# A change to a kernel

A Trainium2 kernel in raw Bass. Each change is traced through the code before it is run; then its result is given, and at the end why.

## The inputs

From the reference program:

~~~python
kernel_name = 'mk_gps_d1_gnn_r8_bf3e38'
~~~

The reference program's inputs, by name, type and shape:

~~~text
x: float32 [1250, 768]
src: int32 [21250]
dst: int32 [21250]
L0_gnn_norm_g: float32 [768]
L0_gnn_norm_b: float32 [768]
L0_gnn_W1: float32 [768, 768]
L0_gnn_a_src1: float32 [4, 192]
L0_gnn_a_dst1: float32 [4, 192]
L0_gnn_b1: float32 [768]
L0_gnn_W2: float32 [768, 192]
L0_gnn_a_src2: float32 [2, 96]
L0_gnn_a_dst2: float32 [2, 96]
L0_gnn_b2: float32 [192]
L0_gnn_Wu: float32 [960, 768]
L0_gnn_bu: float32 [768]
L0_mix_qkv_w: float32 [768, 2304]
L0_mix_qkv_b: float32 [2304]
L0_mix_proj_w: float32 [768, 768]
L0_mix_proj_b: float32 [768]
L0_mix_fc1_w: float32 [768, 3072]
L0_mix_fc1_b: float32 [3072]
L0_mix_fc2_w: float32 [3072, 768]
L0_mix_fc2_b: float32 [768]
L0_mix_ln1_w: float32 [768]
L0_mix_ln1_b: float32 [768]
L0_mix_ln2_w: float32 [768]
L0_mix_ln2_b: float32 [768]
L0_ffn_router_w: float32 [4, 768]
L0_ffn_router_b: float32 [4]
L0_ffn_w1: float32 [4, 768, 1536]
L0_ffn_b1: float32 [4, 1536]
L0_ffn_w2: float32 [4, 1536, 768]
L0_ffn_b2: float32 [4, 768]
L0_ffn_ln_g: float32 [768]
L0_ffn_ln_b: float32 [768]
~~~

## The kernel

This version passes the check below. Parts that the changes do not touch are left out, as marked.

~~~python
from contextlib import ExitStack
import concourse.bass as bass
from concourse import mybir
N = 1250
D = 768
TP = 125
NT = N // TP
CH = 418
NCH = 3
NS = CH * NCH
CHUNKS = ((0, 416), (416, 416), (832, 418))
CP = 416
P = 128
# ... lines 14 to 57 left out
NV1 = sum(k for _, k in VROWS)
NV2 = sum(k for _, k in VROWS2)
# ... lines 60 to 85 left out
JOB0 = [NCH * n for n in BEFORE]
# ... lines 87 to 90 left out
STEPS1, STEPS = NT * H1, NT * (H1 + H2)
QJOBS = NCH * KT
# ... lines 93 to 95 left out
def up_order(group):
    if group == 0:
        return [(b, c) for c in range(NCH) for b in range(SIZES[group])]
    if seven(group):
        return [(0, 0), (1, 1), (0, 2), (1, 0), (0, 1), (1, 2)]
    return [(b, c) for b in range(SIZES[group]) for c in range(NCH)]
# ... lines 102 to 112 left out
def chunk_of(t):
    last = (t + 1) * TP - 1
    return max(c for c, (a, n) in enumerate(CHUNKS) if a <= last)
# ... lines 116 to 135 left out
def gps_layer(nc, A, out):
    ctx = ExitStack()
    with ctx:
# ... lines 139 to 164 left out
        follow("pool_first", ("zsel_ok", 1), ("z_zero", 4), ("s_split", 2 * PAIRS[-1]))
# ... lines 166 to 174 left out
        def at(name, value):
            return sem(name), value + kept.get(name, (name, 0))[1]
        def sb(name, shape, dt, stack=ctx):
            return stack.enter_context(nc.sbuf_tensor(name, shape, dt))
# ... lines 179 to 187 left out
        xq_d = dram("xq_d", (2, P, HW, CP), fp32)
# ... lines 189 to 191 left out
        ident = sb("ident", [P, P], fp32)
# ... lines 193 to 201 left out
        S = sb("S", [TP, NT, 8], fp32)
# ... lines 203 to 223 left out
        def area(*groups):
            made, size = {}, 0
            widest = []
            for g in groups:
                n = sum(_bytes(s, d) for _, s, d in g)
# ... lines 229 to 238 left out
        RZ = area([("zsel", [P, KT, P], f32r)], [("spare", [P, D], fp32)])
        zsel = RZ["zsel"]
        def pages(tag, ks):
            return [(f"{tag}_{h}{k}", page, f32r) for k in ks for h in ("hi", "lo")]
        RX = area([("X_hi", [P, KT, N], f32r), ("X_lo", [P, KT, N], f32r)],
# ... lines 244 to 247 left out
                  [(f"md{q}_", [TP, N], fp32) for q in range(2)] + [(f"PT{q}_", [TP, N], fp32) for q in range(2)]
                  + [("G2_", [TP, NT, H2, C2 + 1], fp32), ("ssb2_", [TP, H2, N], fp32), ("rr0_", [TP, N], fp32)],
                  [("X2", [TP, NT - EARLY, D], fp32)] + [(f"cen{q}", [TP, D], fp32) for q in range(2)])
        RT = area([("TOK", [TP, NT, D], fp32)],
# ... lines 252 to 257 left out
        RM = area([("iota", [TP, NS], fp16), ("D1z", [TP, TP], fp16), ("identb", [TP, TP], bf16), ("Zs", [TP, 2 * CH + TP], bf16)]
# ... lines 259 to 263 left out
                  + [(f"S1h{q}_", [TP, NS], bf16) for q in range(RING)] + [(f"D1h{q}_", [TP, TP], bf16) for q in range(RING)]
# ... lines 265 to 272 left out
                  + [(f"T_{k}", [P, HW, CP], f32r) for k in ("hi1", "lo1", "hi2")],
                  [(f"h{k}{b}_", [P, N], f32r) for b in range(2) for k in ("h", "l")] + [("tr0_", [P, CH], fp32)]
                  + [(f"h{k}", [P, N], f32r) for k in ("h2", "l2", "h3")])
        RW = area(pages("wu", range(KT)),
                  [(f"sm{q}", [TP, N], fp32) for q in range(3)] + [("ssb", [TP, H1, N], fp32)],
                  [(f"sm{q}_", [TP, N], fp32) for q in range(3)] + [("out2_0", [TP, H2 * C2], fp32), ("out2_1", [TP, H2 * C2], fp32),
# ... lines 279 to 283 left out
                  + [(f"T_{k}", [P, HW, CP], f32r) for k in ("lo2", "hi3", "lo3")] + [("cp0", [P, CP], fp32)],
# ... lines 285 to 287 left out
                  + [("T_lo2_", [P, HW, CP], f32r), ("qs0", [P, HW, CP], fp32), ("qs1", [P, HW, CP], fp32)],
                  pages("dw___", range(2)) + [("b2r___", [TP, D], fp32), ("tr1___", [P, CH], fp32), ("tr2___", [P, CH], fp32)]
                  + [("xq0", [P, HW, CP], fp32), ("xq1", [P, HW, CP], fp32)])
# ... lines 291 to 305 left out
        X_hi, X_lo, TOK, G, TK = RX["X_hi"], RX["X_lo"], RT["TOK"], RT["G"], RT["TK"]
# ... lines 307 to 316 left out
        cp = [RW["cp0"][:], RZ["spare"][:, 0:CP]]
        ln_g, ln_b = RW["b2r"][:], RZ["spare"][0:TP, :]
        def quarter(r, d):
            return [X_[:, HW * r:HW * r + HW, CHUNKS[d][0]:CHUNKS[d][0] + CP] for X_ in (X_hi, X_lo)]
# ... lines 321 to 323 left out
        X = [(X_hi[:, k, :], X_lo[:, k, :]) for k in range(KT)]
        pa = ctx.enter_context(nc.psum_tensor("pa", [P, 4, 512], fp32))
        pb = ctx.enter_context(nc.psum_tensor("pb", [P, 4, 512], fp32))
# ... lines 327 to 348 left out
        def sums(i):
            return (pa[:, 3, :], pb[:, 0 if i < STEPS1 else 3, :])[i % 2]
        def early_sums(s):
            return pb[0:TP, s, :]
        def apply_banks(r):
            return ((pb[:, 2, :], pb[:, 3, :]), (pa[:, 0, :], pa[:, 3, :]))[r % 2]
        def project_slot(t):
            return (pb[0:TP, 0:2, 0:HD2], pa[0:TP, 1:3, 0:HD2])[t % 2]
        def q_slot(r):
            return (r - QLAST + 2) % QRING
        def down_slot(group, t):
            if group == LASTS[0]:
                return wide(pa, t % 2)
            return wide((pa, pa, pb, pb)[t % 4], t % 2)
# ... lines 363 to 366 left out
        def edge_sums(t):
            return pb if t == 1 else pa
        def graph_slot(u):
            return wide(pa if u >= NT - XFIRST - 1 and (u - NT + XFIRST) % 2 else pb, 0)
        def out2_bank(t):
            return (pb[0:C2, 2, :], pa[0:C2, 0, :])[t == NT - 1]
        def layer_bank(t):
            return (pb[0:TP, 1, :], pa[0:TP, 3, :])[t == NT - 1]
# ... lines 375 to 382 left out
        def _(sp):
# ... lines 384 to 597 left out
        def _(pe):
# ... lines 599 to 609 left out
            def six_transposes(bank4, bank2, src):
                for m in range(KT):
                    last = nc.tensor.transpose(six(bank4, bank2, m), src[:, m * P:(m + 1) * P], ident[0:TP, 0:TP])
# ... lines 613 to 617 left out
            for k in range(2):
                last = nc.tensor.matmul(pb[0:NT, 2, k * P:k * P + NEP], RM["cmm"][:, k, :], ident[0:NEP, 0:NEP], start=True, stop=True)
            last.then_inc(sem("e_bb"), 1)
            pe.wait_ge(*at("s_f", 1))
            for v in range(2):
                for half in range(2):
                    last = nc.tensor.transpose(pb[0:TP, 1, (2 * v + half) * EW:(2 * v + half) * EW + NEP],
                                               RM["ef"][:, v, half * TP:(half + 1) * TP], ident[0:NEP, 0:NEP])
# ... lines 626 to 628 left out
            nc.tensor.transpose(pb[:, 0, 0:NV1], vst[0:NV1, 0:P], ident[0:NV1, 0:NV1])
            nc.tensor.transpose(pb[:, 0, P:P + NV2], vst[0:NV2, P:2 * P], ident[0:NV2, 0:NV2])
            nc.tensor.transpose(pb[0:C2, 0, 2 * P:2 * P + 2], vst[0:2, 2 * P:2 * P + C2], ident[0:2, 0:2]).then_inc(sem("v_tr"), 1)
            pe.wait_ge(*at("e_bc", 1))
            nc.tensor.matmul(pb[0:1, 3, 0:NT], RM["bc"][:, 0:1], ident[0:NT, 0:NT], start=True, stop=True)
            nc.tensor.matmul(pb[0:1, 3, 16:16 + NT], RM["bc"][:, 2:3], ident[0:NT, 0:NT], start=True, stop=True)
# ... lines 635 to 642 left out
            def edge_counts(t):
# ... lines 644 to 648 left out
                for c in range(NCH):
# ... lines 650 to 655 left out
                with pe.Fori(0, turns[t][0]) as p:
                    for q in range(RING):
                        pe.wait_ge(*at(f"oh{q}", p + turns[t][1] + 1 if t else p + 1))
                        for c in range(NCH):
                            last = nc.tensor.matmul(acc[0:TP, c, 0:CH], RM[f"D1h{q}"][:], RM[f"S1h{q}"][:, c * CH:(c + 1) * CH],
                                                    start=False, stop=True, skip_group_check=True)
                        last.then_inc(sem(f"oh_used{q}"), 1)
                nc.tensor.matmul(acc[0:TP, NCH - 1, 0:2], RM["D1z"][:], RM["iota"][:, 0:2], start=False, stop=True,
                                 skip_group_check=True).then_inc(sem("e_acc"), 1)
            def x_transposes(u):
                pe.wait_ge(*at("ln_xn", u + 1))
                if u:
                    pe.wait_ge(*at("x_ev", u))
                else:
                    pe.wait_ge(*at("e_sb", XFIRST))
                six_transposes(pb[:, 3, :], pb[:, 2, :], TOK[:, u, :]).then_inc(sem("x_tr"), 1)
            def graph_product(u, between=lambda k: None):
                pe.wait_ge(*at("x_lo", u + 1))
                if u == NT - XFIRST - 1:
                    pe.wait_ge(*at("e_sb", NT))
                if u:
                    pe.wait_ge(*at("wt_ev", u if u < NT - XFIRST - 1 else u - 1))
                token_tile(graph_slot(u), u, X, wu, [PG_WU + k for k in range(KT)], between).then_inc(sem("wt_mm"), 1)
            def constant_row():
                pe.wait_ge(*at("c0_w", KT))
                for c in range(2):
                    last = nc.tensor.matmul(pa[0:TP, 2 + c, 0:HD2], ones[:, 0:TP], RE["c0w"][:, c * HD2:(c + 1) * HD2], start=True, stop=True)
                last.then_inc(sem("c0_mm"), 1)
            pe.wait_ge(*at("bnd", 1))
            pe.wait_ge(*at("c_const", 4))
            turns_of(0)
            for t in range(NT):
                edge_counts(t)
                for u in x_tiles(t):
                    x_transposes(u)
                    if u:
                        graph_product(u - 1, lambda k: {1: turns_of, 3: turns_before}.get(k, lambda n: None)(t + 1))
                    else:
                        turns_of(t + 1)
                        turns_before(t + 1)
            for u in range(NT - XFIRST, NT):
                x_transposes(u)
                if u == NT - XFIRST:
                    pe.wait_ge(*at("e_sb", NT))
                graph_product(u - 1)
            graph_product(NT - 1)
            def spread_columns(bank, scores, heads):
                for h in range(heads):
                    last = nc.tensor.transpose(bank[:, h * TP:(h + 1) * TP], scores[:, h:h + 1].broadcast_to([TP, TP]), ident[0:TP, 0:TP])
                return last
            def half_tile(n, used=0):
                c, t = unit(n)
                cols, bank = columns(t), pb[0:TP, 2 + n % 2, 0:HD2]
                for k, ((xh_, xl_), (wh_, wl_)) in enumerate(zip(X, w1)):
                    if n == 0:
                        pe.wait_ge(*at("bw_split", PG_W1 + k + 1))
                    for q, (x_, w_) in enumerate(((xh_, wh_), (xh_, wl_), (xl_, wh_))):
                        last = nc.tensor.matmul(bank, x_[:, cols], w_[:, c * HD2:(c + 1) * HD2],
                                                start=(k == 0 and q == 0), stop=(k == KT - 1 and q == 2))
                    if k < used:
                        last.then_inc(sem("x_used"), 1)
                last.then_inc(sem("g_mm"), 1)
            def spread(n):
                pe.wait_ge(*at("g_s", n + 1))
                if n >= 2:
                    pe.wait_ge(*at("ssb_ev", n - 1))
                c, t = unit(n)
                spread_columns(pb[0:TP, n % 2, :], S[:, t, 2 * c:2 * c + 2], 2).then_inc(sem("ssb_mm"), 1)
            pe.wait_ge(*at("x_ev", NT))
            for n in range(2 * NT):
                if n >= 2:
                    pe.wait_ge(*at("g_ev", n - 1))
                half_tile(n, used=2 if n == 2 * NT - 1 else 0)
                if n == 0:
                    constant_row()
                if n == 1:
                    pe.wait_ge(*at("wt_ev", NT))
# ... lines 733 to 741 stand in the diff
                        last = nc.tensor.transpose(pa[0:TP, q, (j - a) * TP:(j - a + 1) * TP], sm[i % 3][:, columns(j)], ident[0:TP, 0:TP])
                    last.then_inc(sem("at_tr"), 1)
            def weights_back_part(s, part):
                i = STEPS1 + s
                if part:
                    pe.wait_ge(*at("at_ex", i + 1))
                    nc.tensor.transpose(pb[0:TP, 2 + s, 0:TP], sm[i % 3][:, columns(NT - 1)], ident[0:TP, 0:TP]).then_inc(sem(f"tb{s}"), 1)
                    return
                pe.wait_ge(*at(f"xa{s}", 1))
                for q, (a, b) in enumerate(GROUPS):
                    pe.wait_ge(*at("at_ev" if q else "at_e0", 2 * (i - 1) + q if q else i))
                    for j in range(a, min(b, NT - 1)):
                        last = nc.tensor.transpose(pa[0:TP, q, (j - a) * TP:(j - a + 1) * TP], sm[i % 3][:, columns(j)], ident[0:TP, 0:TP])
                    last.then_inc(sem("at_tr"), 1)
            def gather_part(s, part, between=lambda j: None):
                i = STEPS1 + s
                if part:
                    pe.wait_ge(*at(f"ev{s}", 1))
                    j = NT - 1
                    nc.tensor.matmul(early_sums(s)[:, P:P + C2 + 1], RX[f"PT{i % 2}"][:, columns(j)], RX["G2"][:, j, s, :], start=True, stop=True,
                                     skip_group_check=True).then_inc(sem("at_o"), 1)
                    return
                pe.wait_ge(*at("at_e0", i + 1))
                pe.wait_ge(*at("at_ev", 2 * i + 2))
                pe.wait_ge(*at("at_n", STEPS1))
                pe.wait_ge(*at("ssb2_ev", NT - 1))
                for j in range(NT - 1):
                    between(j)
                    nc.tensor.matmul(early_sums(s)[:, 0:C2 + 1], RX[f"PT{i % 2}"][:, columns(j)], RX["G2"][:, j, s, :],
                                     start=(j == 0), stop=(j == NT - 2), skip_group_check=True)
            def gather(i, between=lambda j: None):
                layer, t, h = step_of(i)
                pe.wait_ge(*at("at_e0", i + 1))
                pe.wait_ge(*at("at_ev", 2 * i + 2))
                if i >= 2:
                    pe.wait_ge(*at("at_n", i - 1))
                n = C1 + 1 if layer == 1 else C2 + 1
                for j in range(NT):
                    between(j)
                    rows = G[:, j, h, :] if layer == 1 else RX["G2"][:, j, h, :]
# ... lines 782 to 787 stand in the diff
                    pe.wait_ge(*at("o1_lo", t))
                six_transposes(pb[:, 2, :], pb[:, 3, :], RX[f"out1_{t % 2}"][:]).then_inc(sem("o1_tr"), 1)
            def last_back(part):
                t = NT - 1
                pe.wait_ge(*at("at_n", H1 * (t + 1) - 1 + part))
                if part == 0:
                    pe.wait_ge(*at("o1_lo", t))
                for m in blocks_of(part):
                    last = nc.tensor.transpose(six(pb[:, 2, :], pb[:, 3, :], m), RX[f"out1_{t % 2}"][:, m * P:(m + 1) * P], ident[0:TP, 0:TP])
                last.then_inc(sem("o1_tr"), 1)
            def second_layer(t):
                pe.wait_ge(*at("o1_lo", t + 1))
                pe.wait_ge(*at("bw_split", PG_W2 + 2))
                if t:
                    pe.wait_ge(*at("ssb2_ev", t))
                layer_products(t, range(KT)).then_inc(sem("h2_mm"), 1)
            def layer_products(t, blocks):
                for m in blocks:
                    for x_, n in ((RX["o1h"], 2 * C1), (RX["o1l"], C1)):
                        last = nc.tensor.matmul(layer_bank(t)[:, 0:n], x_[:, m, 0:TP], RE[f"w2c{m // 4}"][:, m % 4, 0:n],
                                                start=(m == 0 and n == 2 * C1), stop=(m == KT - 1), skip_group_check=True)
                return last
            def spread2(t):
                pe.wait_ge(*at("g2_s", t + 1))
                pe.wait_ge(*at("h2_ev", t + 1))
                spread_columns(layer_bank(t), S2[:, t, :], H2).then_inc(sem("ssb2_mm"), 1)
            def out2_back(t):
                pe.wait_ge(*at("at_n", STEPS1 + H2 * (t + 1)))
                if 0 < t < NT - 1:
                    pe.wait_ge(*at("o2_lo", t))
                for g in range(H2):
                    last = nc.tensor.transpose(out2_bank(t)[:, g * P:g * P + TP], RW[f"out2_{t % 2}"][:, g * C2:(g + 1) * C2], ident[0:TP, 0:TP])
                last.then_inc(sem("o2_tr"), 1)
            def out2_wu(t):
                pe.wait_ge(*at("o2_lo", t + 1))
                pe.wait_ge(*at("bw_split", PG_WB + H2))
                if t:
                    pe.wait_ge(*at("xg_ev", t))
                for g in range(H2):
                    xh_, xl_ = RW[f"o2h{t % 2}"], RW[f"o2l{t % 2}"]
                    for n, (x_, w_) in enumerate(((xh_, wbp[g][0]), (xh_, wbp[g][1]), (xl_, wbp[g][0]))):
                        for c in range(2):
                            last = nc.tensor.matmul(pb[0:TP, c, 0:HD2], x_[:, g, 0:TP], w_[:, c * HD2:(c + 1) * HD2],
                                                    start=(g == 0 and n == 0), stop=(g == H2 - 1 and n == 2))
                last.then_inc(sem("wb_mm"), 1)
            pe.wait_ge(*at("g_one", 1))
            weights_back(0)
            spread(2 * NT - 1)
            weights_back(1)
            gather(0)
            pe.wait_ge(*at("ssb_ev", 2 * NT))
            gather(1)
            for i in range(2, STEPS1):
                every(i, 10, H1, spread2)
                weights_back(i)
                if i == STEPS1 - 1:
                    second_layer(NT - 2)
                    gather(i - 1, lambda j: spread2(NT - 2) if j == NT // 2 else None)
                elif i > 2:
                    gather(i - 1)
                every(i, 5, H1, out1_back)
                if i < STEPS1 - 1:
                    every(i, 7, H1, second_layer)
            gather(STEPS1 - 1, lambda j: last_back(0) if j == NT // 2 else None)
            weights_back_part(0, 0)
            last_back(1)
            pe.wait_ge(*at("o1_lo", NT))
            layer_products(NT - 1, blocks_of(0))
            pe.wait_ge(*at("o1_lo", NT + 1))
            layer_products(NT - 1, blocks_of(1)).then_inc(sem("h2_mm"), 1)
            pe.wait_ge(*at("g2_one", 1))
            gather_part(0, 0, lambda j: spread2(NT - 1) if j == NT // 2 else None)
            weights_back_part(1, 0)
            weights_back_part(0, 1)
# ... lines 862 to 872 stand in the diff
                every(i - STEPS1, 6, H2, out2_wu)
            def mix_back(t):
                pe.wait_ge(*at("xs_a", t + 1))
                if t:
                    pe.wait_ge(*at("xm_ev", t))
                six_transposes(pa[:, 1, :], pa[:, 2, :], normed(t)[:]).then_inc(sem("xm_tr"), 1)
            def kv_product(n):
                g, t = divmod(n, NT)
                pe.wait_ge(*at("k_ok", n + 1))
                for m in range(3):
                    last = nc.tensor.matmul(pa[:, 3 if g == 0 else 0, m * (P + 2):(m + 1) * (P + 2)], RT[f"kt{n % 2}"][:, m * P:(m + 1) * P],
                                            RT[f"vt{n % 2}"][:, m, :], start=(t == 0 and m == 0), stop=(t == NT - 1), skip_group_check=True)
                last.then_inc(sem("kvp"), 1)
            gather(STEPS - 1)
            mix_back(0)
            out2_back(NT - 2)
            out2_wu(NT - 3)
            out2_back(NT - 1)
            mix_back(1)
            out2_wu(NT - 2)
            for n in range(2 * NT):
                g, t = divmod(n, NT)
                if g == 0:
                    pe.wait_ge(*at("xm_lo", t + 1))
                if n == 1:
                    pe.wait_ge(*at("xg_ev", NT))
                if n >= 2:
                    pe.wait_ge(*at("kv_ev", n - 1))
                token_tile(wide(pb, (n + 1) % 2), t, X, kvw[g], [kv_page(g, k) for k in range(KT)]).then_inc(sem("kv_mm"), 1)
                if n == 0:
                    out2_wu(NT - 1)
                if n:
                    kv_product(n - 1)
                if n + 2 < NT:
                    mix_back(n + 2)
            def q_job(r):
                c, m = divmod(r, KT)
                o, w = CHUNKS[c]
                if r >= 2:
                    pe.wait_ge(*at("q_e", r - 1))
                for kk in range(KT):
                    if r == 0:
                        pe.wait_ge(*at("bw_split", PG_Q + kk + 1))
                    (wh_, wl_), (xh_, xl_) = wq[kk], X[kk]
                    for n, (w_, x_) in enumerate(((wh_, xh_), (wh_, xl_), (wl_, xh_))):
                        last = nc.tensor.matmul(pb[:, r % 2, 0:w], w_[:, m * P:(m + 1) * P], x_[:, o:o + w],
                                                start=(kk == 0 and n == 0), stop=(kk == KT - 1 and n == 2))
                last.then_inc(sem("qg_mm"), 1)
            def q_parts(r):
                w = CHUNKS[r // KT][1]
                return RT[f"q_hi{q_slot(r)}"][:, 0:w], RT[f"q_lo{q_slot(r)}"][:, 0:w]
            def q_sum(r):
                c, m = divmod(r, KT)
                w = CHUNKS[c][1]
                qh, ql = q_parts(r)
                pe.wait_ge(*at("q_lo", r + 1))
                for n, (w_, x_) in enumerate(((RE["kd_hi"], qh), (RE["kd_hi"], ql), (RE["kd_lo"], qh))):
                    last = nc.tensor.matmul(pa[0:NHEAD, 1 + c % 2, 0:w], w_[:, m, :], x_, start=(m == 0 and n == 0), stop=(m == KT - 1 and n == 2))
                last.then_inc(sem("q_den"), 1)
            def q_apply(r):
                c, m = divmod(r, KT)
                w = CHUNKS[c][1]
                qh, ql = q_parts(r)
                num, den = apply_banks(r)
                if r >= 2:
# ... lines 938 to 946 stand in the diff
            pe.wait_ge(*at("kv_ev", 2 * NT))
            q_job(0)
            kv_product(2 * NT - 1)
            for r in range(1, QRING + 1):
                q_job(r)
                if r == 3:
                    pe.wait_ge(*at("mats", 1))
                    q_sum(0)
                if r >= 3:
                    q_sum(r - 2)
            for r in range(QLAST):
                q_apply(r)
                if r + QRING + 1 < QJOBS:
                    q_job(r + QRING + 1)
                if r + QRING - 1 < QJOBS:
                    q_sum(r + QRING - 1)
            def project(t):
                pe.wait_ge(*at("att", KT * (chunk_of(t) + 1)))
                if t == 0:
                    pe.wait_ge(*at("q_e", QJOBS))
                if t == 1:
                    pe.wait_ge(*at("z_ok", NCH))
                if t >= 2:
                    pe.wait_ge(*at("l_x1", t - 1))
                token_tile(project_slot(t), t, X, wp, [PG_PJ + k for k in range(KT)]).then_inc(sem("pj_mm"), 1)
            def tile_back(t):
                pe.wait_ge(*at("l_xh", t + 1))
                if t < 2:
                    pe.wait_ge(*at("att", QJOBS - 1 + t))
                else:
                    pe.wait_ge(*at("l_ev", t - 1))
                six_transposes(*apply_banks(t), RM[f"xl{t % 2}"]).then_inc(sem("l_tr"), 1)
            for t in range(3):
                project(t)
                q_apply(QLAST + 2 * t)
                q_apply(QLAST + 2 * t + 1)
            for t in range(3, NT):
                project(t)
                for u in {3: (0, 1)}.get(t, (t - 2,)):
                    tile_back(u)
            def back_to_features(src, t):
                return six_transposes(pb[:, 2 * (t % 2), :], pb[:, 2 * (t % 2) + 1, :], src)
            def up_job(group, b, c, j):
                o, n = CHUNKS[c]
                wh_, wl_ = uw[slot_of(group, b)]
                pe.wait_ge(*at("bw_split", up_page(group, b) + 1))
                if j >= 4:
                    pe.wait_ge(*at("up_act", j - 3))
                if group in LASTS and c == 1:
                    pe.wait_ge(*at("t_hi", T_HIGHS * (1 + LASTS.index(group))))
                for kk in range(KT):
                    for q, (w_, x_) in enumerate(((wh_, X_hi), (wh_, X_lo), (wl_, X_hi))):
                        last = nc.tensor.matmul(pb[:, (j - JOB0[group]) % 4, 0:n], w_[:, kk, :], x_[:, kk, o:o + n],
                                                start=(kk == 0 and q == 0), stop=(kk == KT - 1 and q == 2))
                last.then_inc(sem("up_mm"), 1)
            def down_job(group, t):
                if down_before(group, t) >= 0:
                    pe.wait_ge(*at("dn_acc", down_before(group, t) + 1))
                if t == 2:
                    pe.wait_ge(*at("up_act", JOB0[group + 1]))
                pe.wait_ge(*at("h_lo", hidden_of(group, chunk_of(t))))
                token_tile(down_slot(group, t), t, [(hb_hi[k], hb_lo[k]) for k in range(SIZES[group])], dw,
                           [down_page(group, k) for k in range(SIZES[group])]).then_inc(sem("dn_mm"), 1)
            def half_product(bank, slot, half, right, fresh):
                wh_, wl_ = uw[slot]
                xh_, xl_ = right
                for kk in range(HW):
                    for q, (w_, x_) in enumerate(((wh_, xh_), (wh_, xl_), (wl_, xh_))):
                        last = nc.tensor.matmul(pb[:, bank, 0:CP], w_[:, HW * half + kk, :], x_[:, kk, :], start=(fresh and kk == 0 and q == 0),
                                                stop=(kk == HW - 1 and q == 2), skip_group_check=True)
                last.then_inc(sem("up_mm"), 1)
            def whole_product(b):
                o, n = CHUNKS[2]
                wh_, wl_ = uw[b]
                for kk in range(KT):
                    for q, (w_, x_) in enumerate(((wh_, X_hi), (wh_, X_lo), (wl_, X_hi))):
                        last = nc.tensor.matmul(pb[:, 3, 0:n], w_[:, kk, :], x_[:, kk, o:o + n],
                                                start=(kk == 0 and q == 0), stop=(kk == KT - 1 and q == 2))
                last.then_inc(sem("up_mm"), 1)
            def seven_products(group):
                i, j, built = PAIRS[group], JOB0[group], T_STEPS * (1 + (group > MLP_GROUPS))
                T = [(T_hi[n], T_lo[n]) for n in range(3)]
                pe.wait_ge(*at("up_act", j))
                pe.wait_ge(*at("s_split", 2 * i + 1))
                half_product(0, 0, 0, quarter(0, 0), True)
                pe.wait_ge(*at("t_st", built - 6))
                pe.wait_ge(*at("bw_split", up_page(group, 1) + 1))
                half_product(1, 3, 1, T[0], True)
                pe.wait_ge(*at("u_cp", 3 * i + 1))
                half_product(0, 2, 0, T[1], False)
                half_product(2, 0, 1, quarter(1, 0), True)
                pe.wait_ge(*at("u_cp", 3 * i + 2))
                pe.wait_ge(*at("t_st", built))
                half_product(0, 3, 0, T[2], False)
                whole_product(0)
                pe.wait_ge(*at("s_split", 2 * i + 2))
                pe.wait_ge(*at("u_cp", 3 * i + 3))
                half_product(0, 1, 1, quarter(0, 1), False)
                pe.wait_ge(*at("c_sum", 3 * i + 2))
                half_product(1, 2, 1, quarter(1, 1), False)
                pe.wait_ge(*at("up_act", j + 3))
                whole_product(1)
            def group_jobs(group, hook=lambda n: None):
                if group not in FIRSTS:
                    pe.wait_ge(*at("dn_acc", NT * (group - 1) + 8))
                if seven(group):
                    seven_products(group)
                    return
                for n, (b, c) in enumerate(up_order(group)):
                    up_job(group, b, c, JOB0[group] + n)
                    hook(n)
            def first_group(n):
                if n == 0:
                    tile_back(NT - 2)
                if n == 1:
                    tile_back(NT - 1)
                    pe.wait_ge(*at("l_ev", NT - 1))
                    pe.wait_ge(*at("l_x", 7))
                if n == 3:
                    pe.wait_ge(*at("l_x", NT))
            pe.wait_ge(*at("l_x1", NT - 1))
            pe.wait_ge(*at("l_x", 4))
            group_jobs(0, first_group)
            for t in range(NT):
                down_job(0, t)
            for g in range(1, MLP_GROUPS):
                group_jobs(g)
                if g < MLP_GROUPS - 1:
                    for t in range(NT):
                        down_job(g, t)
# ... lines 1077 to 1082 stand in the diff
                pe.wait_ge(*at("y_xh", t + 1))
                if t >= 2:
                    pe.wait_ge(*at("y_ev", t - 1))
                last = back_to_features(TK[:, t, :], t)
                if t == NT - 2:
                    last = column_sums(pb[:, 2 * (t % 2) + 1, 2 * TP:], t)
                last.then_inc(sem("y_tr"), 1)
            def router():
                pe.wait_ge(*at("r_pool", 1))
                for m in range(KT):
                    o = VC["ffn_router_w"] + m
                    last = nc.tensor.matmul(pa[0:1, 0, 32:32 + EXP], pooled[:, m:m + 1], V[:, o:o + KT * (EXP - 1) + 1:KT],
                                            start=(m == 0), stop=(m == KT - 1))
                last.then_inc(sem("r_log"), 1)
            def column_sums(bank, t):
                for m in range(KT):
                    last = nc.tensor.matmul(bank[:, m:m + 1], TK[:, t, m * P:(m + 1) * P], ones[0:TP, 0:1], start=True, stop=True)
                return last
            def scaled_sums(bank, t):
                for m in range(KT):
                    nc.tensor.matmul(bank[:, m:m + 1], x2s[t % 3][:, m * P:(m + 1) * P], rs[:, 0, t:t + 1], start=(m == 0), stop=False,
                                     skip_group_check=True)
                return nc.tensor.matmul(bank[:, 0:KT], ones[0:TP, :], nm[:, t:t + 1].broadcast_to([TP, KT]), start=False, stop=True,
                                        skip_group_check=True)
            pe.wait_ge(*at("up_act", JOB0[MLP_GROUPS]))
            for t in range(NT):
                down_job(MLP_GROUPS - 1, t)
                if t >= 1:
                    norm_transposes(t - 1)
            norm_transposes(NT - 1)
            def first_expert_group(n):
                if n == 1:
                    pe.wait_ge(*at("r_gates", 1))
                    nc.tensor.matmul(pa[:, 0, 8:8 + TOPK], ones_row[:], rt[0:1, 20:20 + TOPK], start=True, stop=True
                                     ).then_inc(sem("r_gb"), 1)
                if n < 2:
# ... lines 1119 to 1124 stand in the diff
                else:
                    group_jobs(g)
                for t in range(NT):
                    down_job(g, t)
        @block.gpsimd
        def _(pool):
            ch = Chain(pool, sem("pool_chain"))
            g_ = nc.gpsimd
            zf = RE["c0w"][:].rearrange("p (m a n) -> p m a n", m=KT, a=2)
            for m in (ident, tri, RM["identb"], RM["Zs"]):
                g_.memset(m[:], 0.0)
            g_.memset(kdm[:], 1.0)
            g_.memset(zf, 0.0)
            g_.memset(ones[:], 1.0)
            g_.memset(ones_row[:], 1.0)
            for name, value in (("eps5", 1e-5), ("eps8", 1e-8), ("big", BIG), ("tiny", 1e-30)):
                g_.memset(V[:, VC[name]:VC[name] + 1], value)
            g_.memset(rt[:], -3e38)
            g_.memset(RM["ec"][:, 0:4 * EW].rearrange("p (v n) -> p v n", v=4)[:, :, NEP:EW], -1.0)
            ch.link(g_.memset(bdiag[:], 1.0))
            g_.affine_select(out=ident[:], in_=ident[:], compare_op=ALU.not_equal, fill=1.0, base=0,
                             pattern=[[-1, P]], channel_multiplier=1).then_inc(sem("cst"), 1)
            g_.affine_select(out=tri[:], in_=tri[:], compare_op=ALU.is_ge, fill=1.0, base=0,
                             pattern=[[-1, NT]], channel_multiplier=1).then_inc(sem("cst"), 1)
            ix, bc = RM["ix"], RM["bc"]
            g_.iota(ix[:, 0, :], pattern=[[1, NEP]], base=1, channel_multiplier=0, allow_small_or_imprecise_dtypes=True)
            g_.iota(ix[:, 1, :], pattern=[[-1, NEP]], base=NEP, channel_multiplier=0, allow_small_or_imprecise_dtypes=True)
            g_.iota(bc[:, 6:7], pattern=[[0, 1]], base=0, channel_multiplier=TP, allow_small_or_imprecise_dtypes=True)
            g_.iota(bc[:, 7:8], pattern=[[0, 1]], base=TP, channel_multiplier=TP, allow_small_or_imprecise_dtypes=True
                    ).then_inc(sem("e_ix"), 1)
            g_.iota(RM["iota"][:], pattern=[[1, NS]], base=0, channel_multiplier=0, allow_small_or_imprecise_dtypes=True
                    ).then_inc(sem("c_const"), 1)
            g_.memset(RM["D1z"][:], 0.0).then_inc(sem("c_const"), 1)
            for m in (RM["identb"][:], RM["Zs"][:, CH:CH + TP]):
                g_.affine_select(out=m, in_=m, compare_op=ALU.not_equal, fill=1.0, base=0,
                                 pattern=[[-1, TP]], channel_multiplier=1).then_inc(sem("c_const"), 1)
            blocks = bdiag[:].rearrange("p (a n) -> p a n", n=HD)
            ch.link(g_.affine_select(out=blocks, in_=blocks, compare_op=ALU.is_ge, fill=0.0, base=0,
                                     pattern=[[-HD, 2], [0, HD]], channel_multiplier=1))
            g_.affine_select(out=blocks, in_=blocks, compare_op=ALU.is_ge, fill=0.0, base=HD - 1,
                             pattern=[[HD, 2], [0, HD]], channel_multiplier=-1)
            ch.link(g_.affine_select(out=kdm[:], in_=kdm[:], compare_op=ALU.is_ge, fill=0.0, base=0,
                                     pattern=[[P, KT], [-HD, NHEAD]], channel_multiplier=1))
            ch.link(g_.affine_select(out=kdm[:], in_=kdm[:], compare_op=ALU.is_ge, fill=0.0, base=HD - 1,
                                     pattern=[[-P, KT], [HD, NHEAD]], channel_multiplier=-1))
            ch.link(g_.affine_select(out=zf, in_=zf, compare_op=ALU.not_equal, fill=1.0, base=0,
                                     pattern=[[-2, KT], [-1, 2], [0, HD]], channel_multiplier=1))
            g_.tensor_copy(zsel[:].rearrange("p m (a n) -> p m a n", a=2), zf).then_inc(sem("zsel_ok"), 1)
            def split(i, hi, lo, src):
                pool.wait_ge(*at(f"bw_in{i % NRAW}", page_landed(i)))
                ch.link(g_.tensor_copy(hi, src))
                g_.tensor_tensor(lo, src, hi.bitcast(fp32), ALU.subtract).then_inc(sem("bw_split"), 1)
            def split_page(i, pair):
                split(i, pair[0][:], pair[1][:], raw[i % NRAW][:])
            pool.wait_ge(*at("x_tr", NT))
            pool.wait_ge(*at("xn_out", 32 * NT))
            g_.memset(G[:, :, :, C1:C1 + 1], 1.0).then_inc(sem("g_one"), 1)
            pool.wait_ge(*at("g_mm", 2 * NT))
            g_.memset(RX["G2"][:, :, :, C2:C2 + 1], 1.0).then_inc(sem("g2_one"), 1)
            pool.wait_ge(*at("sn", 2))
            pool.wait_ge(*at("ssb_mm", 2 * NT))
            for k in range(2):
                pool.wait_ge(*at("at_st", 3 + 2 * k))
                i, n = PG_W2 + k, (4, 2)[k]
                w = RE[f"w2c{k}"]
                split(i, w[:, :, 0:C1], w[:, :, C1:2 * C1], raw[i % NRAW][:, 0:n * C1].rearrange("p (k n) -> p k n", n=C1))
# ... lines 1191 to 1208 left out
            for q in range(2):
                for k in ("hi", "lo"):
                    last = g_.memset(RE[f"z_{k}{q}"][:].bitcast(fp32), 0.0)
                    last.then_inc(sem("z_zero"), 1)
# ... lines 1213 to 1294 left out
        def _(act):
# ... lines 1296 to 1315 left out
            def x_out(u):
                act.wait_ge(*at("x_tr", u + 1))
                for n, dst in enumerate((X_hi[:, :, columns(u)], RE["fx"][:])):
# ... lines 1319 to 1333 left out
            for t in range(NT):
# ... lines 1335 to 1350 left out
                A_(t0[:].rearrange("p (c n) -> p c n", c=NCH), edge_sums(t)[0:TP, 0:NCH, 0:CH], ACT.Copy).then_inc(sem("e_sb"), 1)
# ... lines 1352 to 1378 left out
            A_(w2(RE["c0"][:]), pa[0:TP, 2:4, 0:HD2], ACT.Copy).then_inc(sem("c0_ev"), 1)
# ... lines 1380 to 1428 left out
            def back_out(i):
# ... lines 1430 to 1432 left out
                A_(RX[f"PT{i % 2}"][:, 0:4 * TP], pa[0:TP, 0, 0:4 * TP], ACT.Copy).then_inc(sem("at_e0"), 1)
            def divided(i):
# ... lines 1435 to 1440 left out
                dst = (RX if layer == 1 else RW)[f"out{layer}_{t % 2}"][:, h * n:(h + 1) * n]
# ... lines 1442 to 1561 left out
            def x_out(t):
# ... lines 1563 to 1565 left out
                for m in range(KT):
                    last = A_(RT[f"ft{t % 2}"][:, m, :], six(pa[:, 1, :], pa[:, 2, :], m), ACT.Identity,
# ... lines 1568 to 1586 left out
            def q_parts(r):
                m, w = r % KT, CHUNKS[r // KT][1]
# ... lines 1589 to 1593 left out
            def z_out(r):
                w = CHUNKS[r // KT][1]
# ... lines 1596 to 1649 left out
            def job_out(group, n, func, bias, src):
                j = JOB0[group] + n
                b, c = up_order(group)[n]
                w = CHUNKS[c][1]
# ... lines 1654 to 1663 left out
            def up(group, func, bias):
# ... lines 1665 to 1676 left out
                for n, (b, c) in enumerate(up_order(group)):
                    act.wait_ge(*at("up_mm", PROD0[group] + n + 1))
                    job_out(group, n, func, bias, pb[:, n % 4, 0:CHUNKS[c][1]])
# ... lines 1680 to 1684 left out
            def pair_out(group, func, bias):
                i, p = PAIRS[group], PROD0[group]
                def keep(q, n):
                    A_(cp[q], pb[:, 0, 0:CP], ACT.Copy).then_inc(sem("u_cp"), 1)
# ... lines 1689 to 1701 left out
                job_out(group, 2, func, bias, pb[:, 3, 0:CHUNKS[2][1]])
                act.wait_ge(*at("up_mm", p + 7))
                job_out(group, 3, func, bias, pb[:, 0, 0:CP])
# ... lines 1705 to 1707 left out
                job_out(group, 5, func, bias, pb[:, 3, 0:CHUNKS[2][1]])
# ... lines 1709 to 1752 left out
        def _(dve):
# ... lines 1754 to 1827 left out
            def x_low(u):
                dve.wait_ge(*at("x_ev", u + 1))
                v.tensor_tensor(X_lo[:, :, columns(u)], RE["fx"][:], X_hi[:, :, columns(u)].bitcast(fp32), ALU.subtract
# ... lines 1831 to 1962 left out
            def back_out_part(s, part):
# ... lines 1964 to 1971 left out
                v.tensor_copy(dst[:, 4 * TP:8 * TP], pa[0:TP, 1, 0:4 * TP]).then_inc(sem("at_ev"), 1)
                dve.wait_ge(*at("at_tr", 3 * i + 3))
                v.tensor_copy(dst[:, columns(NT - 2)], pa[0:TP, 2, 0:TP]).then_inc(sem("at_ev"), 1)
# ... lines 1975 to 1986 left out
            def back_out(i):
                if i >= 2:
                    dve.wait_ge(*at("at_o", i - 1))
                for q, (a, b) in enumerate(GROUPS):
                    if q:
                        dve.wait_ge(*at("at_tr", 3 * i + q + 1))
                        v.tensor_copy(RX[f"PT{i % 2}"][:, a * TP:b * TP], pa[0:TP, q, 0:(b - a) * TP]).then_inc(sem("at_ev"), 1)
# ... lines 1994 to 2103 left out
            def split_tile(t, ft, ready, done):
                cols = columns(t)
                dve.wait_ge(*at(ready, t + 1))
                ch.link(v.tensor_copy(X_hi[:, :, cols], ft))
                v.tensor_tensor(X_lo[:, :, cols], ft, X_hi[:, :, cols].bitcast(fp32), ALU.subtract).then_inc(sem(done), 1)
# ... lines 2109 to 2119 left out
            for n in range(2 * NT):
# ... lines 2121 to 2133 left out
                if n == NT:
                    dve.wait_ge(*at("kvp", NT))
                    v.tensor_copy(RT["KVf"][:, 0:3, :], pa[:, 3, 0:3 * (P + 2)].rearrange("p (m n) -> p m n", m=3)).then_inc(sem("kvf"), 1)
            dve.wait_ge(*at("kvp", 2 * NT))
            v.tensor_copy(RT["KVf"][:, 3:6, :], pa[:, 0, 0:3 * (P + 2)].rearrange("p (m n) -> p m n", m=3)).then_inc(sem("kvf"), 1)
            def queries(r):
                w = CHUNKS[r // KT][1]
# ... lines 2141 to 2148 left out
            def denominators(c):
                w = CHUNKS[c][1]
                zr, zh, zl = RE["zr"][:, 0:w], RE[f"z_hi{c % 2}"][0:NHEAD, 0:w], RE[f"z_lo{c % 2}"][0:NHEAD, 0:w]
                dve.wait_ge(*at("q_den", KT * (c + 1)))
                dve.wait_ge(*at("z_zero", 4))
                if c >= 2:
                    dve.wait_ge(*at("q_ap", KT * (c - 1)))
                ch.link(v.reciprocal(zr, pa[0:NHEAD, 1 + c % 2, 0:w]))
                ch.link(v.tensor_copy(zh, zr))
                v.tensor_tensor(zl, zr, zh.bitcast(fp32), ALU.subtract).then_inc(sem("z_ok"), 1)
            def attended(r):
                c, m = divmod(r, KT)
                o, w = CHUNKS[c]
# ... lines 2162 to 2164 left out
                ch.link(v.tensor_copy(X_hi[:, m, o:o + w], at_))
                v.tensor_tensor(X_lo[:, m, o:o + w], at_, X_hi[:, m, o:o + w].bitcast(fp32), ALU.subtract).then_inc(sem("att"), 1)
# ... lines 2167 to 2208 left out
            def hidden(group, mish=None, hook=lambda n: None):
                i = PAIRS[group]
                for n, (b, c) in enumerate(up_order(group)):
                    j = JOB0[group] + n
                    o, w = CHUNKS[c]
                    z = tr[j % 3][:, 0:w]
                    if seven(group) and n == 0:
# ... lines 2216 to 2223 left out
                        v.tensor_tensor(tr[j % 3][:, 0:CP], pb[:, 2, 0:CP], cp[0], ALU.add).then_inc(sem("c_sum"), 1)
                        dve.wait_ge(*at("u_cp", 3 * i + 3))
                        v.tensor_tensor(tr[(j + 1) % 3][:, 0:CP], pb[:, 1, 0:CP], cp[0], ALU.add).then_inc(sem("c_sum"), 1)
                    if seven(group) and n == 4:
                        dve.wait_ge(*at("h_lo", j))
                        dve.wait_ge(*at("up_mm", PROD0[group] + 8))
                        v.tensor_tensor(z, pb[:, 1, 0:CP], cp[1], ALU.add).then_inc(sem("c_sum"), 1)
# ... lines 2231 to 2349 left out
            v.scalar_tensor_tensor(out=pooled[:], in0=pa[:, 0, 0:KT], scalar=1.0 / N, in1=pooled[:], op0=ALU.mult, op1=ALU.add
# ... lines 2351 to 2353 left out
            ch.link(v.tensor_tensor(rt[0:1, 0:EXP], pa[0:1, 0, 32:32 + EXP], rb[:], ALU.add))
# ... lines 2355 to 2369 left out
            ch.link(v.tensor_copy(gate[:, 0:TOPK], pa[:, 0, 8:8 + TOPK]))
# ... lines 2371 to 2438 left out
~~~

## The check

Each version is built for the chip and then run in the instruction-level simulator with its race detector on. The run must end, and the outputs must be finite and agree with the reference within bounds. A version can fail by a data race, a semaphore race, a deadlock, NaN or inf, wrong values, a read of memory that it has not written, or a refusal by the build. The simulator fills memory that was never written with NaN and refuses most reads of bytes that still belong to an earlier tile.

## Change 1, to the kernel above

~~~diff
--- before.py
+++ after.py
@@ -733,9 +733,11 @@
                     pe.wait_ge(*at("c0_ev", 1))
                 if n >= 1:
                     spread(n - 1)
-            def weights_back(i):
+            def weights_back(i, early=0):
                 pe.wait_ge(*at("at_ex", i + 1))
                 for q, (a, b) in enumerate(GROUPS):
+                    if q == 1:
+                        constants(2, early)
                     if i:
                         pe.wait_ge(*at("at_ev" if q else "at_e0", 2 * (i - 1) + q if q else i))
                     for j in range(a, b):
@@ -782,6 +784,9 @@
                     last = nc.tensor.matmul(sums(i)[0:TP, 0:n], RX[f"PT{i % 2}"][:, columns(j)], rows,
                                             start=(j == 0), stop=(j == NT - 1))
                 last.then_inc(sem("at_o"), 1)
+            def constants(bank, n):
+                for _ in range(n):
+                    nc.tensor.matmul(pb[:, bank, 2 * P:3 * P], ident[:], ident[:], start=True, stop=True, skip_group_check=True)
             def out1_back(t):
                 pe.wait_ge(*at("at_n", H1 * (t + 1)))
                 if t:
@@ -862,11 +867,14 @@
             gather_part(1, 0)
             weights_back_part(1, 1)
             gather_part(0, 1)
+            constants(1, 9)
             gather_part(1, 1)
             for i in range(STEPS1 + 2, STEPS):
                 if i == STEPS1 + 2:
                     pe.wait_ge(*at("ev1", 1))
-                weights_back(i)
+                if i == STEPS1 + 4:
+                    constants(2, 7)
+                weights_back(i, 9 if i == STEPS1 + 2 else 0)
                 if STEPS1 + 2 < i:
                     gather(i - 1)
                 every(i - STEPS1, 4, H2, out2_back)
@@ -938,9 +946,11 @@
                     pe.wait_ge(*at("att", r - 1))
                 for n, (w_, x_) in enumerate(((RE["n_hi"], qh), (RE["n_hi"], ql), (RE["n_lo"], qh))):
                     nc.tensor.matmul(num[:, 0:w], w_[:, m, :], x_, start=(n == 0), stop=(n == 2))
+                if r == 0:
+                    for _ in range(13):
+                        nc.tensor.matmul(den[:, 0:w], zsel[:, m, :], X_hi[:, 0, CHUNKS[NCH - 1][0]:CHUNKS[NCH - 1][0] + w], start=True, stop=True)
+                    pe.wait_ge(*at("z_zero", 4))
                 pe.wait_ge(*at("z_ok", c + 1))
-                if r == 0:
-                    pe.wait_ge(*at("z_zero", 4))
                 for n, z_ in enumerate((RE[f"z_hi{c % 2}"], RE[f"z_lo{c % 2}"])):
                     last = nc.tensor.matmul(den[:, 0:w], zsel[:, m, :], z_[:, 0:w], start=(n == 0), stop=(n == 1))
                 last.then_inc(sem("q_ap"), 1)
@@ -1077,6 +1087,8 @@
             def norm_transposes(t):
                 if t == NT - 1:
                     pe.wait_ge(*at("dn_acc", NT * MLP_GROUPS - 1))
+                    for _ in range(6):
+                        nc.tensor.matmul(pa[:, 1, 0:CP], X_hi[:, 0, 0:P], X_hi[:, 0, 0:CP], start=True, stop=True)
                     pe.wait_ge(*at("y_rs", t + 1))
                     scaled_sums(pa[:, 0, :], t).then_inc(sem("y_sum"), 1)
                     router()
@@ -1119,6 +1131,8 @@
                     pe.wait_ge(*at("y_x", (7, NT)[n]))
             pe.wait_ge(*at("y_ev", NT - 1))
             pe.wait_ge(*at("y_x", 4))
+            for _ in range(13):
+                nc.tensor.matmul(pb[:, 0, 0:CP], X_hi[:, 0, 0:P], X_hi[:, 0, 0:CP], start=True, stop=True)
             for g in range(MLP_GROUPS, ALL_GROUPS):
                 if g == MLP_GROUPS:
                     group_jobs(g, first_expert_group)
~~~

### Trace

1. The hunks in order.
- H1: `weights_back` gains `early`; `constants(2, early)` is placed before group `q == 1`. Touches pb bank 2.
- H2: new `constants(bank, n)`: n matmuls `ident` × `ident` into `pb[:, bank, 256:384]`, all 128 partitions, `start=True`.
- H3: `constants(1, 9)` between `gather_part(0, 1)` and `gather_part(1, 1)`; `constants(2, 7)` at `i == STEPS1 + 4`; `early = 9` at `i == STEPS1 + 2`.
- H4: `q_apply(0)` gains 13 matmuls into `den` from `zsel` and `X_hi[:, 0, 832:832 + w]`; the `z_zero` wait moves ahead of `z_ok`.
- H5: `norm_transposes(NT - 1)` gains 6 matmuls into `pa[:, 1, 0:416]` from `X_hi`.
- H6: 13 matmuls into `pb[:, 0, 0:416]` from `X_hi` before the expert groups.
No semaphore increments change and no buffer is added.

2. Legality. `ident` is [128, 128] fp32 on both sides; the output is 128 fp32 columns inside one bank. H4 to H6 use f32r for both operands, K = 128, widths 416 ≤ 512, even. With r = 0, w = 416 and columns 832..1247 lie below N = 1250. `constants` is defined after `weights_back` but before its first call. `weights_back(0)` now runs `constants(2, 0)`, which emits nothing. All operands are legal.

3. `constants(1, 9)`: does it break the sums in `early_sums(1) = pb[0:TP, 1, :]`? The Trainium skill, PSUM, states that a starting matmul clears the written-bits of the whole bank but not the data. `gather_part(1, 0)` has finished its group (j = 0..8) in columns 0..C2; the data survives. `gather_part(1, 1)` uses `start=True, stop=True` into columns 128..128+C2. The dummy columns are 256..383. `out2_back` places C2 on partitions, so C2 ≤ 128; at C2 = 128 column 256 would overlap, but `gather_part(1, 1)` is issued later and overwrites it. The values stay right.

4. Is another engine reading pb bank 1 then? Earlier users: `layer_bank(t)` for t < 9, closed by `pe.wait_ge(*at("ssb2_ev", NT - 1))` in `gather_part`, after which PE itself writes the bank. The reader of `early_sums(1)` needs the `at_o` increment of `gather_part(1, 1)`, which is issued after the dummies, and matmuls complete in program order. The reader of `early_sums(0)` is on bank 0. With the earlier users closed and the later reader held by `at_o`, the window, between two existing PE writes to bank 1, is closed.

5. `constants(2, 9)` inside `weights_back(STEPS1 + 2)`. Last writer of pb bank 2: `weights_back_part(0, 1)` transposes into `pb[0:TP, 2, 0:TP]` and increments `tb0`. Its evacuation signals `ev0`, and `gather_part(0, 1)` waits `ev0 >= 1` before reading the PT column it fills. That wait precedes the dummies on PE. Before that, bank 2 held `last_back` output, closed by `pe.wait_ge(*at("o1_lo", NT + 1))`. The next writer other than the dummies is `out2_back(0)`, not before step 4. The dummies land in an idle bank; pa banks 0 to 2 used by the transposes are untouched.

6. `constants(2, 7)` at step `i - STEPS1 = 4`, before `weights_back`. Has `out2_back(0)` already written `pb[0:C2, 2, :]`, with a reader in flight? The body of `every` is left out. Its call `every(i - STEPS1, 4, H2, out2_back)` carries offset 4 and stands after `weights_back(i)` and `gather(i - 1)` in the trip. Cross-check with the wait: `out2_back(0)` waits `at_n >= STEPS1 + H2`, which needs gathers up to step H2 − 1 divided. At the end of trip 4, `gather(STEPS1 + 3)` has been issued, enough for H2 ≤ 4; g·128 + 125 ≤ 512 also bounds H2 ≤ 4. The offset places the first call at the end of trip 4, after the dummies. Their columns 256..383 are then overwritten by the g = 2 transpose if it exists, or never read. In trips 2 and 3 `sums(i)` uses pa bank 3 and pb bank 3, not pb bank 2.

7. H4, the bank. `apply_banks(0)` gives `den = pb[:, 3, :]`. Its previous use is a `kv` token tile in `wide(pb, 1)`, closed by `pe.wait_ge(*at("kv_ev", 2 * NT))` before `q_job(0)`. `q_job` writes `pb[:, r % 2]`, banks 0 and 1 only. The real `den` group follows with `start=(n == 0)` over the same 416 columns and overwrites the dummies; its reader needs `q_ap`, incremented on that group.

8. H4, the operands. Is `X_hi[:, 0, 832:1248]` being rewritten? `attended(r)` writes `X_hi[:, m, o:o + w]`; chunk 2, m = 0 is r = 12. `attended(0)` writes columns 0..415, disjoint, and depends on `q_ap >= 1`, which follows the dummies anyway. The columns were written by the mix tiles, which PE waited for through `xm_lo` up to 10 in the kv loop. `zsel` is written by Pool with `zsel_ok`; a PE wait on `zsel_ok` is not among the printed lines. Pool increments `g_one` later, and PE waited `g_one >= 1` long before. The existing `zsel` matmul sat behind `z_zero` and `z_ok`, and the dummies now read ahead of both. `follow("pool_first", ("zsel_ok", 1), ("z_zero", 4), ...)` chains these counts; its body is left out. PE has by then waited on `bw_split` values that Pool increments after chained `ch.link` steps issued after the `zsel` copy, so the copy is ordered in practice. Swapping two consecutive waits changes nothing for the real matmuls.

9. H5, pa bank 1. For the last MLP group, `down_slot` returns `wide(pa, t % 2)` when the group is `LASTS[0]`: t = 8 uses banks 0 and 1, t = 9 banks 2 and 3. The dummies follow `wait dn_acc >= NT * MLP_GROUPS - 1`, meaning tiles 0..8 are evacuated; the same wait frees pa bank 0 for `scaled_sums`. Tile 9 is being read from banks 2 and 3, not 1. The next writer, the first expert `down_job`, starts fresh. The read of `X_hi[:, 0, 0:416]` covers tiles 0..3 (columns 0..499). Are their rewrites after the norm complete? PE last waited `y_ev >= 7` in `norm_transposes(8)`. The lines that increment `y_ev` and `y_x` are left out. If `y_ev` marks the write of the high part, this closes it directly; if the split on DVE follows, `y_xh >= 9`, waited in the same call, comes five tiles later in the pipeline. Nothing printed shows the write outstanding.

10. H6, pb bank 0. `back_to_features` for t = 8 uses pb banks 0 and 1; `pe.wait_ge(*at("y_ev", NT - 1))` covers tiles 0..8. `y_x >= 4` covers columns 0..499 of `X_hi`, which includes 0..415. The first `up_job` writes `pb[:, 0, 0:n]` with a fresh start; its j ≥ 4 wait on `up_act` is already exceeded by `up_act >= JOB0[MLP_GROUPS]`. Both bank and operand are ordered.

11. Weighing. Every added matmul writes columns that are unread or overwritten by a starting matmul, no open accumulation group shares its bank, and no wait count moves, so no deadlock arises. The riskiest new accesses are the `X_hi` read in H5, resting on `y_ev`/`y_xh` whose producers are unprinted, and the early `zsel` read; the riskiest bank write, pa bank 1, is closed by `pe.wait_ge(*at("dn_acc", NT * MLP_GROUPS - 1))`. The forecast is a pass, with a data race the likeliest alternative.

Verdict before the run: it passes the check (chance of passing: 77 in 100).

### Result

The version passed the check.

## Why change 1 passed

A near version failed with a data race:

~~~text
PsumBankConflict: PSUM bank conflict (core 0): DVE READ(pa) and the earlier PE WRITE(pa) both use PSUM bank 2, partitions 0-31, and nothing orders them: the earlier instruction is PE instruction #2564 and engine DVE is only synchronized with PE instructions through #2552.
Prior Instruction I-3888 :  PE Matmult out=[dt.float32@pa_set+1280:[[2048, 128], [1, 128]]] in=[dt.float32@ident_set:[[128, 128], [1, 128]], dt.float32@ident_set:[[128, 128], [1, 128]]] start_tensor_calc=True stop_tensor_calc=True tile_size=(128, 128) tile_position=(0, 0) 
[cut]
~~~

From that version to this one:

~~~diff
--- before.py
+++ after.py
@@ -734,7 +734,9 @@
                 if n >= 1:
                     spread(n - 1)
-            def weights_back(i):
+            def weights_back(i, early=0):
                 pe.wait_ge(*at("at_ex", i + 1))
                 for q, (a, b) in enumerate(GROUPS):
+                    if q == 1:
+                        constants(2, early)
                     if i:
                         pe.wait_ge(*at("at_ev" if q else "at_e0", 2 * (i - 1) + q if q else i))
@@ -783,7 +785,7 @@
                                             start=(j == 0), stop=(j == NT - 1))
                 last.then_inc(sem("at_o"), 1)
-            def constants(n):
+            def constants(bank, n):
                 for _ in range(n):
-                    nc.tensor.matmul(pa[:, 2, 2 * P:3 * P], ident[:], ident[:], start=True, stop=True, skip_group_check=True)
+                    nc.tensor.matmul(pb[:, bank, 2 * P:3 * P], ident[:], ident[:], start=True, stop=True, skip_group_check=True)
             def out1_back(t):
                 pe.wait_ge(*at("at_n", H1 * (t + 1)))
@@ -866,13 +868,12 @@
             weights_back_part(1, 1)
             gather_part(0, 1)
-            constants(9)
+            constants(1, 9)
             gather_part(1, 1)
             for i in range(STEPS1 + 2, STEPS):
                 if i == STEPS1 + 2:
                     pe.wait_ge(*at("ev1", 1))
-                    constants(9)
                 if i == STEPS1 + 4:
-                    constants(7)
-                weights_back(i)
+                    constants(2, 7)
+                weights_back(i, 9 if i == STEPS1 + 2 else 0)
                 if STEPS1 + 2 < i:
                     gather(i - 1)
~~~

The rule comes from the Trainium skill, PSUM: two engines on one bank × quadrant collide even at disjoint columns, so each filler matmul needs a bank with no unordered reader. The message agrees.

The near version's fillers wrote `pa[:, 2, 2 * P:3 * P]`. The message's offset 1280 is 2·512 + 256, with `ident` as both inputs. DVE evacuates that bank in `back_out` at `q == 2`.

The likely writer is `constants(7)` at `i == STEPS1 + 4`. It is issued after `weights_back(STEPS1 + 3)` and `gather(STEPS1 + 2)`. That gather waits `at_ev` only for step `STEPS1 + 2`, so the copy for step `STEPS1 + 3` is unordered. The gap from #2552 to #2564 fits ten gather matmuls followed by fillers, if waits are not numbered. The two calls of 9 came after the `at_ev` wait in `gather_part(1, 0)`. The real transposes into that bank are protected by the wait on `at_ev` at `2 * (i - 1) + q`, which stands inside `weights_back`, after the fillers.

This version holds through `pb[:, bank, 2 * P:3 * P]`. Bank 2 of pb was released by the `ev0` wait in `gather_part(0, 1)`, if the unprinted increment of `ev0` stands on the copy out of that bank. It likely stays idle until the first `out2_back`, whose timing depends on the unprinted `every`. Bank 1's fillers are issued before `gather_part(1, 1)` increments `at_o`. The chip was not run.

The trace in hindsight. Steps 5 and 6 decided it by finding pb bank 2 free behind the `ev0` wait and pa banks 0 to 2 untouched. Step 11 ranked the `X_hi` and `zsel` reads and pa bank 1 highest, whereas the near run failed on the bank chosen in `constants`.

Several steps rested on left-out lines: step 6 on `every`, step 4 on the reader of `early_sums(1)`, step 5 on the producer of `ev0`, step 7 on `wide`, step 8 on `follow`, and step 9 on `wide`, `LASTS` and the producers of `y_ev` and `y_xh`. The pass settles these doubts for the simulator's race detector only.

To carry over. When filler matmuls with unread output are added, find the last ScalarE or VectorE reader of the whole target PSUM bank, whatever its columns. Check that a PE wait that proves that read complete stands before the fillers, and not only before the next real write.
